# A change to a kernel

A Trainium2 kernel in Tile. Each change is traced through the code before it is run; then its result is given, and at the end why.

## The inputs

The reference program's inputs, by name, type and shape:

~~~text
L0_attn_x: float32 [8, 1024, 256]
L0_attn_w_qkv: float32 [768, 256]
L0_attn_w_proj: float32 [256, 256]
L0_attn_b_proj: float32 [256]
L0_ffn_gate_w: float32 [16, 256]
L0_ffn_gate_b: float32 [16]
L0_ffn_We1: float32 [16, 256, 128]
L0_ffn_be1: float32 [16, 128]
L0_ffn_We2: float32 [16, 128, 256]
L0_ffn_be2: float32 [16, 256]
L0_ffn_We3: float32 [16, 256, 128]
L0_ffn_be3: float32 [16, 128]
L0_ffn_ws1: float32 [256, 256]
L0_ffn_bs1: float32 [256]
L0_ffn_ws2: float32 [256, 256]
L0_ffn_bs2: float32 [256]
L0_ffn_ws3: float32 [256, 256]
L0_ffn_bs3: float32 [256]
~~~

## The kernel

This version passes the check below. Lines that stand in the diff are not repeated here, as marked.

~~~python
from contextlib import ExitStack
# ... lines 2 to 10 stand in the diff
PSUM = bass.MemoryType.PSUM
P = 128
BIG = 3.0e38
LN_EPS = 1e-5
ATTN_EPS = 1.1920928955078125e-07
@with_exitstack
def macaron_kernel(
# ... lines 18 to 31 stand in the diff
    ws3: bass.AP,
    bs2: bass.AP,
    bcol: bass.AP,
    out: bass.AP,
# ... lines 36 to 43 stand in the diff
    TB = 512
    TPB = TB // P
# ... lines 46 to 113 stand in the diff
        out=headmask[:], in_=headmask[:], pattern=[[-HD, P // HD], [0, HD]],
        compare_op=ALU.is_ge, fill=0.0, base=0, channel_multiplier=1,
    )
    nc.gpsimd.affine_select(
        out=headmask[:], in_=headmask[:], pattern=[[HD, P // HD], [0, HD]],
# ... lines 119 to 184 stand in the diff
                nc.tensor.matmul(
                    pg[:, j, :], xnT[:, c, j * P : (j + 1) * P], gwT[:, c, :],
                    start=(c == 0), stop=(c == NC - 1),
                )
        sm = rp.tile([P, NT], F32, tag="sm", name=f"sm_{name}")
        pr = rp.tile([P, NT, E], F32, tag="pr", name=f"pr_{name}")
        nc.vector.tensor_reduce(sm[:], pg[:], axis=AX.X, op=ALU.max)
        nc.vector.tensor_tensor(
            pr[:], pg[:], sm[:].unsqueeze(2).to_broadcast([P, NT, E]), ALU.subtract
        )
        nc.scalar.activation(pr[:], pr[:], AF.Exp)
        nc.vector.tensor_reduce(sm[:], pr[:], axis=AX.X, op=ALU.add)
        nc.vector.reciprocal(sm[:], sm[:])
# ... lines 198 to 204 stand in the diff
        )
        pairs = sc.rearrange("p j (q two) -> p (j q) two", two=2)
        npair = NT * E // 2
        hi = rp.tile([P, npair], F32, tag="hi", name=f"hi_{name}")
        lo = rp.tile([P, npair], F32, tag="lo", name=f"lo_{name}")
        nc.vector.tensor_tensor(hi[:], pairs[:, :, 0], pairs[:, :, 1], ALU.max)
        nc.vector.tensor_tensor(lo[:], pairs[:, :, 0], pairs[:, :, 1], ALU.min)
        hv = hi.rearrange("p (g two) -> p g two", two=2)
        lv = lo.rearrange("p (g two) -> p g two", two=2)
        gs = rp.tile([P, NT, NG], F32, tag="gs", name=f"gs_{name}")
        g2 = rp.tile([P, NT * NG], F32, tag="g2", name=f"g2_{name}")
        l2 = rp.tile([P, NT * NG], F32, tag="l2", name=f"l2_{name}")
        gsv = gs.rearrange("p j g -> p (j g)")
        nc.vector.tensor_tensor(l2[:], lv[:, :, 0], lv[:, :, 1], ALU.max)
        nc.vector.tensor_tensor(g2[:], hv[:, :, 0], hv[:, :, 1], ALU.min)
# ... lines 220 to 427 stand in the diff
    import numpy as _np
    import concourse.bacc as _bacc
    from concourse.bass_utils import run_bass_kernel_spmd as _run
# ... lines 431 to 454 stand in the diff
    arrays, args = {}, []
    for name, v in given.items():
        v = _np.ascontiguousarray(v)
        arrays[f"in_{name}_dram"] = v
        args.append(
            nc.dram_tensor(
                f"in_{name}_dram", v.shape, mybir.dt.from_np(v.dtype), kind="ExternalInput"
            ).ap()
        )
    args.append(nc.dram_tensor("out_0_dram", _SHAPE, F32, kind="ExternalOutput").ap())
    with tile.TileContext(nc) as tc:
        macaron_kernel(tc, *args)
    r = _run(nc, [arrays], core_ids=[0])
    return r.results[0]["out_0_dram"]
~~~

## The check

Each version is built for the chip and then run in the instruction-level simulator with its race detector on. The run must end, and the outputs must be finite and agree with the reference within bounds. A version can fail by a data race, a semaphore race, a deadlock, NaN or inf, wrong values, a read of memory that it has not written, or a refusal by the build. The simulator fills memory that was never written with NaN and refuses most reads of bytes that still belong to an earlier tile. Tile gives a tile its slot at its first write; tiles of one tag take their slots in the order in which the code first writes them, while other ready work may be reordered; a deadlock over slots is found when the kernel is built.

## Change 1, to the kernel above

~~~diff
--- before.py
+++ after.py
@@ -2,9 +2,13 @@
 import concourse.bass as bass
 import concourse.tile as tile
 from concourse import mybir
+from concourse.ap import dram_disjoint_views
 from concourse.masks import make_identity
 from concourse._compat import with_exitstack
 F32 = mybir.dt.float32
+I32 = mybir.dt.int32
+BF16 = mybir.dt.bfloat16
+U32 = mybir.dt.uint32
 AF = mybir.ActivationFunctionType
 ALU = mybir.AluOpType
 AX = mybir.AxisListType
@@ -18,14 +22,13 @@
     ctx: ExitStack,
     tc: tile.TileContext,
     x: bass.AP,
-    w_qkvT: bass.AP,
+    w_qkT: bass.AP,
+    w_v: bass.AP,
     w_projT: bass.AP,
     b_proj: bass.AP,
     gate_wT: bass.AP,
     gate_b: bass.AP,
-    we1: bass.AP,
-    we2: bass.AP,
-    we3: bass.AP,
+    wexp: bass.AP,
     be2: bass.AP,
     ws1: bass.AP,
     ws2: bass.AP,
@@ -36,8 +39,10 @@
 ):
     nc = tc.nc
     B, N, D = x.shape
-    E, _, INTER = we1.shape
+    E = wexp.shape[1]
+    WROW = wexp.shape[2]
     HD = 16
+    H = D // HD
     NT = N // P
     NC = D // P
     NS = ws1.shape[1] // P
@@ -46,68 +51,80 @@
     NB = N // TB
     NG = 4
     EPG = E // NG
-    EQ = 4
-    assert INTER == P and TB % P == 0
+    T = B * N
+    K = 2
+    RB = 256
+    NR = RB // P
+    NBLK = (K * T) // RB + E - 1
+    CAP = T + RB
+    VL = 8
+    NBP = -(-NBLK // VL) * VL
+    MB = T // RB
     const = ctx.enter_context(tc.tile_pool(name="const", bufs=1))
     wp = ctx.enter_context(tc.tile_pool(name="weights", bufs=1))
     xpool = ctx.enter_context(tc.tile_pool(name="xres", bufs=3))
-    xnp = ctx.enter_context(tc.tile_pool(name="xn", bufs=2))
-    fnp = ctx.enter_context(tc.tile_pool(name="ffn", bufs=2))
-    atp = ctx.enter_context(tc.tile_pool(name="attn", bufs=1))
-    zp = ctx.enter_context(tc.tile_pool(name="z", bufs=2))
-    hp = ctx.enter_context(tc.tile_pool(name="h", bufs=4))
-    rp = ctx.enter_context(tc.tile_pool(name="route", bufs=2))
+    big = ctx.enter_context(tc.tile_pool(name="big", bufs=3))
+    mid = ctx.enter_context(tc.tile_pool(name="mid", bufs=3))
+    rp = ctx.enter_context(tc.tile_pool(name="route", bufs=1))
     ps_h = ctx.enter_context(tc.tile_pool(name="ps_h", bufs=2, space=PSUM))
     ps_y = ctx.enter_context(tc.tile_pool(name="ps_y", bufs=2, space=PSUM))
     ps_m = ctx.enter_context(tc.tile_pool(name="ps_m", bufs=2, space=PSUM))
     x_v = x.rearrange("b (p j) d -> b p j d", p=P)
     out_v = out.rearrange("b (p j) d -> b p j d", p=P)
-    def load_x(b):
+    xs_d = tc.dram_tile([E * CAP, D], F32, name="xs_d")
+    ys_d = tc.dram_tile([NBLK * RB, D], F32, name="ys_d")
+    xk_d = [tc.dram_tile([P, NT, D], F32, name=f"xk_{b}") for b in range(B)]
+    xt_d = [tc.dram_tile([P, NC, N], F32, name=f"xt_{b}") for b in range(B)]
+    xs_views = dram_disjoint_views(xs_d, B * NT * K + E)
+    def load_x(b, src, pieces=1):
         xt = xpool.tile([P, NT, D], F32, tag="x", name=f"x_{b}")
-        nc.sync.dma_start(out=xt[:], in_=x_v[b])
+        n = NT // pieces
+        for i in range(pieces):
+            nc.sync.dma_start(
+                out=xt[:, i * n : (i + 1) * n, :], in_=src[:, i * n : (i + 1) * n, :]
+            )
         return xt
-    xs = {0: load_x(0)}
+    xs = {0: load_x(0, x_v[0], 4)}
     gwT = wp.tile([P, NC, E], F32, name="gwT")
     nc.sync.dma_start(out=gwT[:], in_=gate_wT.rearrange("(c p) e -> p c e", p=P))
     gb = const.tile([P, E], F32, name="gb")
     nc.sync.dma_start(out=gb[:], in_=gate_b.partition_broadcast(P))
-    bc = const.tile([P, 2 * E + 2 * NS], F32, name="bc")
+    bc = const.tile([P, 2 * NS], F32, name="bc")
     nc.sync.dma_start(out=bc[:], in_=bcol)
-    b2 = const.tile([P, D], F32, name="b2")
-    nc.gpsimd.memset(b2[:], 0.0)
-    nc.sync.dma_start(out=b2[0:E, :], in_=be2)
-    nc.sync.dma_start(out=b2[E : E + 1, :], in_=bs2)
-    bpj = const.tile([P, D], F32, name="bpj")
-    nc.sync.dma_start(out=bpj[:], in_=b_proj.partition_broadcast(P))
     ws1_sb = wp.tile([P, NC, NS * P], F32, name="ws1_sb")
     ws3_sb = wp.tile([P, NC, NS * P], F32, name="ws3_sb")
     ws2_sb = wp.tile([P, NS, D], F32, name="ws2_sb")
     nc.scalar.dma_start(out=ws1_sb[:], in_=ws1.rearrange("(c p) i -> p c i", p=P))
     nc.scalar.dma_start(out=ws3_sb[:], in_=ws3.rearrange("(c p) i -> p c i", p=P))
     nc.scalar.dma_start(out=ws2_sb[:], in_=ws2.rearrange("(s p) d -> p s d", p=P))
-    w1_sb, w3_sb, w2_sb = [], [], []
-    for g in range(E // EQ):
-        es = slice(g * EQ, (g + 1) * EQ)
-        for kept, name, src, pat in (
-            (w1_sb, "w1", we1, "e (c p) i -> p e c i"),
-            (w3_sb, "w3", we3, "e (c p) i -> p e c i"),
-            (w2_sb, "w2", we2, "e (c p) d -> p e c d"),
-        ):
-            inner = src.shape[2]
-            t = wp.tile([P, EQ, src.shape[1] // P, inner], F32, name=f"{name}_{g}")
-            nc.scalar.dma_start(out=t[:], in_=src[es].rearrange(pat, p=P))
-            kept.append(t)
-    wqkv_sb = wp.tile([P, NC, 3 * D], F32, name="wqkv_sb")
+    hb2 = const.tile([P, D], F32, name="hb2")
+    nc.sync.dma_start(out=hb2[:], in_=bs2.partition_broadcast(P))
+    nc.vector.tensor_scalar(hb2[:], hb2[:], 0.5, None, ALU.mult)
+    bpj = const.tile([P, D], F32, name="bpj")
+    nc.sync.dma_start(out=bpj[:], in_=b_proj.partition_broadcast(P))
+    xs[1] = load_x(1, x_v[1])
+    wall = wp.tile([P, E, WROW], F32, name="wall")
+    b2all = wp.tile([P, E, D], F32, name="b2all")
+    wqk_sb = wp.tile([P, NC, 2 * D], F32, name="wqk_sb")
+    wv_sb = wp.tile([P, NC, D], F32, name="wv_sb")
     wproj_sb = wp.tile([P, NC, D], F32, name="wproj_sb")
-    nc.sync.dma_start(out=wqkv_sb[:], in_=w_qkvT.rearrange("(c p) f -> p c f", p=P))
-    nc.sync.dma_start(out=wproj_sb[:], in_=w_projT.rearrange("(c p) f -> p c f", p=P))
+    def load_late_weights():
+        for g in range(4):
+            es = slice(g * E // 4, (g + 1) * E // 4)
+            nc.sync.dma_start(out=wall[:, es, :], in_=wexp[:, es, :])
+            nc.sync.dma_start(out=b2all[:, es, :], in_=be2[es].partition_broadcast(P))
+        nc.sync.dma_start(out=wqk_sb[:], in_=w_qkT.rearrange("(c p) f -> p c f", p=P))
+        nc.sync.dma_start(out=wv_sb[:], in_=w_v.rearrange("(c p) f -> p c f", p=P))
+        nc.sync.dma_start(out=wproj_sb[:], in_=w_projT.rearrange("(c p) f -> p c f", p=P))
     ident = const.tile([P, P], F32, name="ident")
     make_identity(nc, ident[:])
     eps_ln = const.tile([P, 1], F32, name="eps_ln")
     nc.gpsimd.memset(eps_ln[:], LN_EPS)
     rev = const.tile([P, E], F32, name="rev")
+    eoff = const.tile([P, E], F32, name="eoff")
     for e in range(E):
         nc.gpsimd.memset(rev[:, e : e + 1], float(E - e))
+        nc.gpsimd.memset(eoff[:, e : e + 1], float(e * CAP))
     headmask = const.tile([P, P // HD, HD], F32, name="headmask")
     nc.gpsimd.memset(headmask[:], 1.0)
     nc.gpsimd.affine_select(
@@ -119,66 +136,88 @@
         compare_op=ALU.is_ge, fill=0.0, base=HD - 1, channel_multiplier=-1,
     )
     mask2d = headmask.rearrange("p h d -> p (h d)")
-    caug = []
-    for i in range(2):
-        t = const.tile([P, NT, P], F32, name=f"caug_{i}")
-        nc.gpsimd.memset(t[:], 0.0)
-        nc.gpsimd.memset(t[:, :, E : E + 1], 1.0)
-        caug.append(t)
-    def layernorm_T(xt, xnT, name):
-        mv = rp.tile([P, NT, 2], F32, tag="mv", name=f"mv_{name}")
+    ones = const.tile([P, P], F32, name="ones")
+    nc.gpsimd.memset(ones[:], 1.0)
+    nlow = const.tile([P, P], F32, name="nlow")
+    nc.gpsimd.memset(nlow[:], -1.0)
+    nc.gpsimd.affine_select(
+        out=nlow[:], in_=nlow[:], pattern=[[-1, P]], compare_op=ALU.is_ge, fill=0.0,
+        base=0, channel_multiplier=1,
+    )
+    scanm = const.tile([P, E, NT], F32, name="scanm")
+    nc.gpsimd.memset(scanm[:], 1.0)
+    nc.gpsimd.memset(scanm[:, :, 0:1], 0.0)
+    iblk = const.tile([P, NBP], F32, name="iblk")
+    nc.gpsimd.iota(
+        iblk[:], pattern=[[1, NBP]], base=0, channel_multiplier=0,
+        allow_small_or_imprecise_dtypes=True,
+    )
+    imb = const.tile([P, MB], F32, name="imb")
+    nc.gpsimd.iota(
+        imb[:], pattern=[[RB, MB]], base=0, channel_multiplier=0,
+        allow_small_or_imprecise_dtypes=True,
+    )
+    def layernorm(xt, name):
+        mv = rp.tile([P, NT, 2], F32, tag="mv", name=f"mv_{name}", bufs=2)
         for j in range(NT):
             st = rp.tile([P, 6], F32, tag="st", name=f"st_{name}_{j}", bufs=4)
             nc.vector.bn_stats(out=st[:], in_=xt[:, j, :])
             nc.vector.bn_aggr(out=mv[:, j, :], in_=st[:])
-            if j == NT // 2 - 1:
-                yield
-        rstd = rp.tile([P, NT], F32, tag="rstd", name=f"rstd_{name}")
+        rstd = rp.tile([P, NT], F32, tag="rstd", name=f"rstd_{name}", bufs=2)
         nc.scalar.activation(rstd[:], mv[:, :, 1], AF.Sqrt, bias=eps_ln[:])
         nc.vector.reciprocal(rstd[:], rstd[:])
-        yield
+        nmr = rp.tile([P, NT], F32, tag="nmr", name=f"nmr_{name}", bufs=2)
+        nc.vector.scalar_tensor_tensor(nmr[:], mv[:, :, 0], -1.0, rstd[:], ALU.mult, ALU.mult)
+        xn = big.tile([P, NT, D], F32, tag="xn", name=f"xn_{name}", bufs=2)
+        for j in range(NT):
+            nc.scalar.activation(
+                xn[:, j, :], xt[:, j, :], AF.Identity, bias=nmr[:, j : j + 1],
+                scale=rstd[:, j : j + 1],
+            )
+        return xn
+    def transposed(xn, name):
+        xnT = big.tile([P, NC, N], F32, tag="xnT", name=f"xnT_{name}", bufs=3)
         for nb in range(NB):
-            xn = xnp.tile([P, TPB, D], F32, tag="xn", name=f"xn_{name}_{nb}")
-            for t in range(TPB):
-                j = nb * TPB + t
-                nc.vector.tensor_scalar(
-                    xn[:, t, :], xt[:, j, :], mv[:, j, 0:1], rstd[:, j : j + 1],
-                    ALU.subtract, ALU.mult,
-                )
             for c in range(NC):
                 pt = ps_m.tile([P, TPB, P], F32, tag="m", name=f"pt_{name}_{nb}_{c}")
                 for t in range(TPB):
-                    nc.tensor.transpose(pt[:, t, :], xn[:, t, c * P : (c + 1) * P], ident[:])
+                    nc.tensor.transpose(
+                        pt[:, t, :], xn[:, nb * TPB + t, c * P : (c + 1) * P], ident[:]
+                    )
                 nc.scalar.copy(
                     xnT[:, c, nb * TB : (nb + 1) * TB], pt.rearrange("p t n -> p (t n)")
                 )
-                yield
-    def pick_first_max(vals, n, name):
+        return xnT
+    def pick_first_max(vals, n, name, oh):
         mx = rp.tile([P, NT], F32, tag=f"mx{n}", name=f"mx_{name}")
         nc.vector.tensor_reduce(mx[:], vals, axis=AX.X, op=ALU.max)
-        oh = rp.tile([P, NT, n], F32, tag=f"oh{n}", name=f"oh_{name}", bufs=3)
-        nc.vector.tensor_tensor(
-            oh[:], vals, mx[:].unsqueeze(2).to_broadcast([P, NT, n]), ALU.is_equal
-        )
-        nc.vector.tensor_tensor(
-            oh[:], oh[:], rev[:, E - n : E].unsqueeze(1).to_broadcast([P, NT, n]), ALU.mult
-        )
-        nc.vector.tensor_reduce(mx[:], oh[:], axis=AX.X, op=ALU.max)
-        nc.vector.tensor_tensor(
-            oh[:], oh[:], mx[:].unsqueeze(2).to_broadcast([P, NT, n]), ALU.is_equal
-        )
-        return oh
-    def pick_top2(vals, n, name):
-        oh1 = pick_first_max(vals[:], n, f"{name}a")
+        nc.vector.tensor_tensor(
+            oh, vals, mx[:].unsqueeze(2).to_broadcast([P, NT, n]), ALU.is_equal
+        )
+        nc.vector.tensor_tensor(
+            oh, oh, rev[:, E - n : E].unsqueeze(1).to_broadcast([P, NT, n]), ALU.mult
+        )
+        nc.vector.tensor_reduce(mx[:], oh, axis=AX.X, op=ALU.max)
+        nc.vector.tensor_tensor(
+            oh, oh, mx[:].unsqueeze(2).to_broadcast([P, NT, n]), ALU.is_equal
+        )
+    def pick_top2(vals, n, name, oh1, oh2):
+        pick_first_max(vals, n, f"{name}a", oh1)
         rest = rp.tile([P, NT, n], F32, tag=f"rest{n}", name=f"rest_{name}")
-        nc.vector.scalar_tensor_tensor(rest[:], oh1[:], -BIG, vals[:], ALU.mult, ALU.add)
-        oh2 = pick_first_max(rest[:], n, f"{name}b")
-        nc.vector.tensor_tensor(oh1[:], oh1[:], oh2[:], ALU.add)
-        return oh1
-    n_prep = [0]
-    def ffn_prepare(xt, name, res):
-        xnT = fnp.tile([P, NC, N], F32, tag="xnT", name=f"xnT_{name}")
-        yield from layernorm_T(xt, xnT, name)
+        nc.vector.scalar_tensor_tensor(rest[:], oh1, -BIG, vals, ALU.mult, ALU.add)
+        pick_first_max(rest[:], n, f"{name}b", oh2)
+    class Route:
+        pass
+    def new_route(which):
+        r = Route()
+        r.oh = rp.tile([P, B * NT, K, E], BF16, tag="oh", name=f"oh_{which}")
+        r.row = rp.tile([P, B * NT, K], F32, tag="row", name=f"row_{which}")
+        r.cw = rp.tile([P, B * NT, K], F32, tag="cw", name=f"cw_{which}", bufs=2)
+        r.base = rp.tile([P, E], F32, tag="base", name=f"base_{which}", bufs=2)
+        nc.gpsimd.tensor_copy(r.base[:], eoff[:])
+        return r
+    def route(r, which, b, xnT):
+        name = f"{which}_{b}"
         pg = ps_m.tile([P, NT, E], F32, tag="m", name=f"pg_{name}")
         for j in range(NT):
             for c in range(NC):
@@ -198,7 +237,6 @@
         nc.vector.tensor_tensor(
             pr[:], pr[:], sm[:].unsqueeze(2).to_broadcast([P, NT, E]), ALU.mult
         )
-        yield
         sc = rp.tile([P, NT, E], F32, tag="sc", name=f"sc_{name}")
         nc.vector.tensor_tensor(
             sc[:], pr[:], gb[:].unsqueeze(1).to_broadcast([P, NT, E]), ALU.add
@@ -220,208 +258,412 @@
         nc.vector.tensor_tensor(g2[:], g2[:], l2[:], ALU.max)
         nc.vector.tensor_tensor(gsv, hv[:, :, 0], hv[:, :, 1], ALU.max)
         nc.vector.tensor_tensor(gsv, gsv, g2[:], ALU.add)
-        keep = pick_top2(gs, NG, f"g_{name}")
-        yield
-        nc.vector.tensor_scalar(keep[:], keep[:], BIG, -BIG, ALU.mult, ALU.add)
+        ka = rp.tile([P, NT, NG], F32, tag="ka", name=f"ka_{name}")
+        kb = rp.tile([P, NT, NG], F32, tag="kb", name=f"kb_{name}")
+        pick_top2(gs[:], NG, f"g_{name}", ka[:], kb[:])
+        nc.vector.tensor_tensor(ka[:], ka[:], kb[:], ALU.add)
+        nc.vector.tensor_scalar(ka[:], ka[:], BIG, -BIG, ALU.mult, ALU.add)
         scv = sc.rearrange("p j (g e) -> p (j g) e", e=EPG)
         nc.vector.tensor_tensor(
             scv, scv,
-            keep.rearrange("p j g -> p (j g)").unsqueeze(2).to_broadcast([P, NT * NG, EPG]),
+            ka.rearrange("p j g -> p (j g)").unsqueeze(2).to_broadcast([P, NT * NG, EPG]),
             ALU.add,
         )
-        top = pick_top2(sc, E, f"e_{name}")
-        yield
-        ca = caug[n_prep[0] % 2]
-        n_prep[0] += 1
-        nc.vector.tensor_tensor(ca[:, :, 0:E], top[:], pr[:], ALU.mult)
-        half = fnp.tile([P, NT, E], F32, tag="half", name=f"half_{name}")
-        nc.vector.tensor_scalar(half[:], ca[:, :, 0:E], 0.5, None, ALU.mult)
-        cT = fnp.tile([P, NT, P], F32, tag="cT", name=f"cT_{name}")
+        js = slice(b * NT, (b + 1) * NT)
+        oh = r.oh[:, js]
+        pick_top2(sc[:], E, f"e_{name}", oh[:, :, 0, :], oh[:, :, 1, :])
+        sel = rp.tile([P, E, NT], F32, tag="sel", name=f"sel_{name}")
+        cum = rp.tile([P, E, NT], F32, tag="cum", name=f"cum_{name}")
+        nc.vector.tensor_tensor(
+            sel.rearrange("p e j -> p j e"), oh[:, :, 0, :], oh[:, :, 1, :], ALU.add
+        )
+        nc.vector.tensor_tensor_scan(
+            cum.rearrange("p e j -> p (e j)"), scanm.rearrange("p e j -> p (e j)"),
+            sel.rearrange("p e j -> p (e j)"), 0.0, ALU.mult, ALU.add,
+        )
+        pr_ = ps_m.tile([P, E * NT + E], F32, tag="m", name=f"prk_{name}")
+        nc.tensor.matmul(
+            pr_[:, 0 : E * NT], nlow[:], sel.rearrange("p e j -> p (e j)"),
+            start=True, stop=False,
+        )
+        nc.tensor.matmul(
+            pr_[:, 0 : E * NT], ones[:], cum.rearrange("p e j -> p (e j)"),
+            start=False, stop=True,
+        )
+        nc.tensor.matmul(
+            pr_[:, E * NT : E * NT + E], ones[:], cum[:, :, NT - 1], start=True, stop=True
+        )
+        rk = rp.tile([P, E, NT], F32, tag="rk", name=f"rk_{name}")
+        nc.vector.tensor_tensor(
+            rk[:], pr_[:, 0 : E * NT].rearrange("p (e j) -> p e j", j=NT),
+            r.base[:].unsqueeze(2).to_broadcast([P, E, NT]), ALU.add,
+        )
+        nc.vector.tensor_tensor(
+            r.base[:], r.base[:], pr_[:, E * NT : E * NT + E], ALU.add
+        )
+        tmp = rp.tile([P, NT, K, E], F32, tag="tmp", name=f"tmp_{name}")
+        nc.vector.tensor_tensor(
+            tmp[:], oh,
+            rk.rearrange("p e j -> p j e").unsqueeze(2).to_broadcast([P, NT, K, E]),
+            ALU.mult,
+        )
+        nc.vector.tensor_reduce(r.row[:, js, :], tmp[:], axis=AX.X, op=ALU.add)
+        rowi = rp.tile([P, NT, K], I32, tag="rowi", name=f"rowi_{name}", bufs=2)
+        nc.vector.tensor_copy(rowi[:], r.row[:, js, :])
+        tmp2 = rp.tile([P, NT, K, E], F32, tag="tmp", name=f"tmp2_{name}")
+        nc.vector.tensor_tensor(
+            tmp2[:], oh, pr[:].unsqueeze(2).to_broadcast([P, NT, K, E]), ALU.mult
+        )
+        nc.vector.tensor_reduce(r.cw[:, js, :], tmp2[:], axis=AX.X, op=ALU.add)
+        nc.vector.tensor_scalar(r.cw[:, js, :], r.cw[:, js, :], 0.5, None, ALU.mult)
+        return rowi
+    def dispatch(b, xn, rowi):
+        for j in range(NT):
+            for k in range(K):
+                v = xs_views[(b * NT + j) * K + k]
+                nc.gpsimd.indirect_dma_start(
+                    out=v[:, :],
+                    out_offset=bass.IndirectOffsetOnAxis(ap=rowi[:, j, k : k + 1], axis=0),
+                    in_=xn[:, j, :], in_offset=None,
+                )
+    def block_map(r, which):
+        cnt = rp.tile([P, E], F32, tag="cnt", name=f"cnt_{which}")
+        nc.vector.tensor_tensor(cnt[:], r.base[:], eoff[:], ALU.subtract)
+        last = rp.tile([1, E], I32, tag="last", name=f"last_{which}")
+        nc.vector.tensor_copy(last[:], r.base[0:1, :])
+        zeros = big.tile([P, NR, D], F32, tag="wc", name=f"zeros_{which}", bufs=2)
+        nc.gpsimd.memset(zeros[:], 0.0)
+        for e0 in range(0, E, VL):
+            _, lv = nc.values_load_multi_w_load_instructions(
+                last[0:1, e0 : e0 + VL], engines=[mybir.EngineType.SP],
+                min_val=0, max_val=E * CAP - RB,
+                skip_runtime_bounds_check_because="counts of rows are at most all tokens",
+            )
+            for e in range(e0, e0 + VL):
+                v = xs_views[B * NT * K + e]
+                nc.sync.dma_start(
+                    out=v[bass.ds(lv[e - e0], RB), :].rearrange("(p s) d -> p s d", s=NR),
+                    in_=zeros[:],
+                )
+        big_ = mid.tile([P, E, MB], F32, tag="u1", bufs=4, name=f"nbt_{which}")
+        nc.vector.tensor_tensor(
+            big_[:], cnt[:].unsqueeze(2).to_broadcast([P, E, MB]),
+            imb[:].unsqueeze(1).to_broadcast([P, E, MB]), ALU.is_gt,
+        )
+        nb_ = rp.tile([P, E], F32, tag="nb", name=f"nb_{which}")
+        nc.vector.tensor_reduce(nb_[:], big_[:], axis=AX.X, op=ALU.add)
+        end = rp.tile([P, E], F32, tag="end", name=f"end_{which}")
+        nc.vector.tensor_tensor_scan(end[:], ones[:, 0:E], nb_[:], 0.0, ALU.mult, ALU.add)
+        cmp_ = big.tile([1, NBP, E], F32, tag="kq", bufs=1, name=f"cmp_{which}")
+        nc.vector.tensor_tensor(
+            cmp_[:], iblk[0:1, :].unsqueeze(2).to_broadcast([1, NBP, E]),
+            end[0:1, :].unsqueeze(1).to_broadcast([1, NBP, E]), ALU.is_ge,
+        )
+        ev = rp.tile([1, NBP], F32, tag="ev", name=f"ev_{which}")
+        rv = rp.tile([1, NBP], F32, tag="rv", name=f"rv_{which}")
+        ok = rp.tile([1, NBP], F32, tag="ok", name=f"ok_{which}")
+        nc.vector.tensor_reduce(ev[:], cmp_[:], axis=AX.X, op=ALU.add)
+        nc.vector.tensor_tensor(
+            cmp_[:], cmp_[:], nb_[0:1, :].unsqueeze(1).to_broadcast([1, NBP, E]), ALU.mult
+        )
+        nc.vector.tensor_reduce(rv[:], cmp_[:], axis=AX.X, op=ALU.add)
+        nc.vector.tensor_scalar(ok[:], ev[:], float(E), float(RB), ALU.is_lt, ALU.mult)
+        nc.vector.tensor_scalar(ev[:], ev[:], float(E - 1), None, ALU.min)
+        nc.vector.tensor_tensor(rv[:], iblk[0:1, :], rv[:], ALU.subtract)
+        nc.vector.tensor_tensor(rv[:], rv[:], ok[:], ALU.mult)
+        r.emap = rp.tile([1, NBP], I32, tag="emap", name=f"emap_{which}", bufs=2)
+        nc.vector.tensor_copy(r.emap[:], ev[:])
+        nc.vector.scalar_tensor_tensor(rv[:], ev[:], float(CAP), rv[:], ALU.mult, ALU.add)
+        r.rmap = rp.tile([1, NBP], I32, tag="rmap", name=f"rmap_{which}", bufs=2)
+        nc.vector.tensor_copy(r.rmap[:], rv[:])
+        shift = rp.tile([P, E], F32, tag="shift", name=f"shift_{which}", bufs=2)
+        nc.vector.tensor_tensor(shift[:], end[:], nb_[:], ALU.subtract)
+        nc.vector.scalar_tensor_tensor(
+            shift[:], shift[:], float(RB), eoff[:], ALU.mult, ALU.subtract
+        )
+        r.shift = shift
+        r.ypos = rp.tile([P, B * NT, K], I32, tag="ypos", name=f"ypos_{which}", bufs=2)
+    def out_rows(r, which, b):
+        js = slice(b * NT, (b + 1) * NT)
+        tmp = rp.tile([P, NT * K, E], F32, tag="tmp", name=f"tmpy_{which}_{b}")
+        nc.vector.tensor_tensor(
+            tmp[:], r.oh[:, js].rearrange("p j k e -> p (j k) e"),
+            r.shift[:].unsqueeze(1).to_broadcast([P, NT * K, E]), ALU.mult,
+        )
+        yp = rp.tile([P, NT * K], F32, tag="yp", name=f"yp_{which}_{b}")
+        nc.vector.tensor_reduce(yp[:], tmp[:], axis=AX.X, op=ALU.add)
+        nc.vector.tensor_tensor(
+            r.ypos[:, js, :].rearrange("p j k -> p (j k)"), yp[:],
+            r.row[:, js, :].rearrange("p j k -> p (j k)"), ALU.add,
+        )
+    def blocks(r, which):
+        evals, rvals = {}, {}
+        st = {}
+        def load(i):
+            if i % VL == 0:
+                _, evals[i // VL] = nc.values_load_multi_w_load_instructions(
+                    r.emap[0:1, i : i + VL], engines=[mybir.EngineType.Pool],
+                    min_val=0, max_val=E - 1,
+                    skip_runtime_bounds_check_because="block_map clamps it",
+                )
+                _, rvals[i // VL] = nc.values_load_multi_w_load_instructions(
+                    r.rmap[0:1, i : i + VL], engines=[mybir.EngineType.SP],
+                    min_val=0, max_val=E * CAP - RB,
+                    skip_runtime_bounds_check_because="block_map clamps it",
+                )
+            ev, rv = evals[i // VL][i % VL], rvals[i // VL][i % VL]
+            xg = mid.tile([P, NR, D], F32, tag="u1", name=f"xg_{which}_{i}", bufs=4)
+            nc.sync.dma_start(
+                out=xg[:], in_=xs_d[bass.ds(rv, RB), :].rearrange("(p s) d -> p s d", s=NR)
+            )
+            wc = big.tile([P, WROW], F32, tag="wc", name=f"wc_{which}_{i}", bufs=2)
+            nc.gpsimd.tensor_copy(wc[:].unsqueeze(1), wall[:, bass.ds(ev, 1), :])
+            b2c = mid.tile([P, D], F32, tag="b2c", name=f"b2c_{which}_{i}", bufs=2)
+            nc.gpsimd.tensor_copy(b2c[:].unsqueeze(1), b2all[:, bass.ds(ev, 1), :])
+            st[i] = (xg, wc, b2c)
+        def first(i):
+            xg, wc, b2c = st[i]
+            pt = ps_m.tile([P, NC, RB], F32, tag="m", name=f"pxg_{which}_{i}")
+            for s in range(NR):
+                for c in range(NC):
+                    nc.tensor.transpose(
+                        pt[:, c, s * P : (s + 1) * P], xg[:, s, c * P : (c + 1) * P], ident[:]
+                    )
+            xgT = mid.tile([P, NC, RB], F32, tag="u2", name=f"xgT_{which}_{i}", bufs=3)
+            nc.scalar.copy(xgT[:], pt[:])
+            p1 = ps_h.tile([P, RB], F32, tag="p1", name=f"q1_{which}_{i}")
+            p3 = ps_h.tile([P, RB], F32, tag="p3", name=f"q3_{which}_{i}")
+            for pt_, o in ((p1, 0), (p3, NC * P)):
+                for c in range(NC):
+                    nc.tensor.matmul(
+                        pt_[:], wc[:, o + c * P : o + (c + 1) * P], xgT[:, c, :],
+                        start=(c == 0), stop=(c == NC - 1),
+                    )
+            h = mid.tile([P, RB], F32, tag="hb", name=f"hb_{which}_{i}", bufs=2)
+            o = 2 * NC * P + D
+            nc.scalar.activation(h[:], p1[:], AF.Silu, bias=wc[:, o : o + 1])
+            nc.vector.scalar_tensor_tensor(
+                h[:], p3[:], wc[:, o + 1 : o + 2], h[:], ALU.add, ALU.mult
+            )
+            st[i] = (h, wc, b2c)
+        def second(i):
+            h, wc, b2c = st.pop(i)
+            py = ps_y.tile([P, NR, D], F32, tag="y", name=f"qy_{which}_{i}")
+            for s in range(NR):
+                nc.tensor.matmul(
+                    py[:, s, :], h[:, s * P : (s + 1) * P],
+                    wc[:, 2 * NC * P : 2 * NC * P + D], start=True, stop=True,
+                )
+            yo = mid.tile([P, NR, D], F32, tag="u3", name=f"yo_{which}_{i}", bufs=2)
+            nc.vector.tensor_tensor(
+                yo[:], py[:], b2c[:].unsqueeze(1).to_broadcast([P, NR, D]), ALU.add
+            )
+            nc.sync.dma_start(
+                out=ys_d[i * RB : (i + 1) * RB, :].rearrange("(p s) d -> p s d", s=NR),
+                in_=yo[:],
+            )
+        for i in range(NBLK):
+            load(i)
+            first(i)
+            if i >= 1:
+                second(i - 1)
+            if i < B:
+                out_rows(r, which, i)
+            yield
+        second(NBLK - 1)
+    def shared_units(xt, xnT, name):
         for nb in range(NB):
-            pt = ps_m.tile([P, TPB, P], F32, tag="m", name=f"pc_{name}_{nb}")
-            for t in range(TPB):
-                nc.tensor.transpose(pt[:, t, :], ca[:, nb * TPB + t, :], ident[:])
-            nc.scalar.copy(cT[:, nb * TPB : (nb + 1) * TPB, :], pt[:])
-            yield
-        res["xnT"], res["half"], res["cT"] = xnT, half, cT
-    def gated(xnT, nb, w1, w3, b1, b3, name):
-        cols = slice(nb * TB, (nb + 1) * TB)
-        p1 = ps_h.tile([P, TB], F32, tag="p1", name=f"p1_{name}")
-        p3 = ps_h.tile([P, TB], F32, tag="p3", name=f"p3_{name}")
-        for pt, w in ((p1, w1), (p3, w3)):
-            for c in range(NC):
-                nc.tensor.matmul(
-                    pt[:], w(c), xnT[:, c, cols], start=(c == 0), stop=(c == NC - 1)
-                )
-        h = hp.tile([P, TB], F32, tag="h", name=f"h_{name}")
-        nc.scalar.activation(h[:], p1[:], AF.Silu, bias=b1)
-        nc.vector.scalar_tensor_tensor(h[:], p3[:], b3, h[:], ALU.add, ALU.mult)
-        return h
-    def shared_unit(xt, r, nb, name):
-        hs = [
-            gated(
-                r["xnT"], nb,
-                lambda c, s=s: ws1_sb[:, c, s * P : (s + 1) * P],
-                lambda c, s=s: ws3_sb[:, c, s * P : (s + 1) * P],
-                bc[:, 2 * E + s : 2 * E + s + 1],
-                bc[:, 2 * E + NS + s : 2 * E + NS + s + 1],
-                f"{name}_s{s}",
-            )
-            for s in range(NS)
-        ]
-        def finish():
+            cols = slice(nb * TB, (nb + 1) * TB)
+            hs = []
+            for s in range(NS):
+                p1 = ps_h.tile([P, TB], F32, tag="p1", name=f"p1_{name}_{nb}_{s}")
+                p3 = ps_h.tile([P, TB], F32, tag="p3", name=f"p3_{name}_{nb}_{s}")
+                for pt, w in ((p1, ws1_sb), (p3, ws3_sb)):
+                    for c in range(NC):
+                        nc.tensor.matmul(
+                            pt[:], w[:, c, s * P : (s + 1) * P], xnT[:, c, cols],
+                            start=(c == 0), stop=(c == NC - 1),
+                        )
+                h = mid.tile([P, TB], F32, tag="u2", name=f"hs_{name}_{nb}_{s}", bufs=3)
+                nc.scalar.activation(h[:], p1[:], AF.Silu, bias=bc[:, s : s + 1])
+                nc.vector.scalar_tensor_tensor(
+                    h[:], p3[:], bc[:, NS + s : NS + s + 1], h[:], ALU.add, ALU.mult
+                )
+                hs.append(h)
+                yield
             for t0 in range(0, TPB, 2):
-                py = ps_y.tile([P, 2, D], F32, tag="y", name=f"py_{name}_{t0}")
+                py = ps_y.tile([P, 2, D], F32, tag="y", name=f"py_{name}_{nb}_{t0}")
                 for t in (t0, t0 + 1):
-                    o = py[:, t - t0, :]
                     for s in range(NS):
                         nc.tensor.matmul(
-                            o, hs[s][:, t * P : (t + 1) * P], ws2_sb[:, s, :],
-                            start=(s == 0), stop=False,
+                            py[:, t - t0, :], hs[s][:, t * P : (t + 1) * P], ws2_sb[:, s, :],
+                            start=(s == 0), stop=(s == NS - 1),
                         )
-                    nc.tensor.matmul(o, r["cT"][:, nb * TPB + t, :], b2[:], start=False, stop=True)
                 j = nb * TPB + t0
                 nc.vector.scalar_tensor_tensor(
                     xt[:, j : j + 2, :], py[:], 0.5, xt[:, j : j + 2, :], ALU.mult, ALU.add
                 )
-        return finish
-    def expert_unit(xt, r, nb, e, name):
-        g, k = e // EQ, e % EQ
-        h = gated(
-            r["xnT"], nb,
-            lambda c: w1_sb[g][:, k, c, :],
-            lambda c: w3_sb[g][:, k, c, :],
-            bc[:, e : e + 1], bc[:, E + e : E + e + 1], name,
-        )
-        def finish():
-            for t0 in range(0, TPB, 2):
-                py = ps_y.tile([P, 2, D], F32, tag="y", name=f"py_{name}_{t0}")
-                for t in (t0, t0 + 1):
-                    nc.tensor.matmul(
-                        py[:, t - t0, :], h[:, t * P : (t + 1) * P], w2_sb[g][:, k, 0, :],
-                        start=True, stop=True,
-                    )
-                for t in (t0, t0 + 1):
-                    j = nb * TPB + t
-                    nc.vector.scalar_tensor_tensor(
-                        xt[:, j, :], py[:, t - t0, :], r["half"][:, j, e : e + 1], xt[:, j, :],
-                        ALU.mult, ALU.add,
-                    )
-        return finish
+                yield
+    def combine(r, which, b, xt):
+        for j in range(NT):
+            g = mid.tile([P, K, D], F32, tag="u1", name=f"g_{which}_{b}_{j}", bufs=4)
+            for k in range(K):
+                nc.gpsimd.indirect_dma_start(
+                    out=g[:, k, :], out_offset=None, in_=ys_d[:, :],
+                    in_offset=bass.IndirectOffsetOnAxis(
+                        ap=r.ypos[:, b * NT + j, k : k + 1], axis=0
+                    ),
+                )
+            for k in range(K):
+                nc.vector.scalar_tensor_tensor(
+                    xt[:, j, :], g[:, k, :], r.cw[:, b * NT + j, k : k + 1], xt[:, j, :],
+                    ALU.mult, ALU.add,
+                )
+            yield
+    def add_bias(xt, bias):
+        nc.gpsimd.tensor_tensor(
+            xt[:], xt[:], bias[:].unsqueeze(1).to_broadcast([P, NT, D]), ALU.add
+        )
     def attention(b, xt):
-        xnT = atp.tile([P, NC, N], F32, tag="axnT", name=f"axnT_{b}")
-        yield from layernorm_T(xt, xnT, f"a{b}")
-        nc.gpsimd.tensor_tensor(
-            xt[:], xt[:], bpj[:].unsqueeze(1).to_broadcast([P, NT, D]), ALU.add
-        )
-        kk = atp.tile([P, NT, D], F32, tag="kk", name=f"kk_{b}")
-        vv = atp.tile([P, NT, NC, P + 2], F32, tag="vv", name=f"vv_{b}")
-        nc.gpsimd.memset(vv[:, :, :, P : P + 2], 1.0)
+        axn = layernorm(xt, f"a{b}")
+        add_bias(xt, bpj)
+        axnT = transposed(axn, f"a{b}")
+        yield
+        kq = big.tile([P, NT, 2 * D], F32, tag="kq", name=f"kq_{b}", bufs=1)
         for j in range(NT):
-            pk = ps_m.tile([P, 2 * D], F32, tag="m", name=f"pk_{b}_{j}")
+            pk = ps_h.tile([P, 2 * D], F32, tag="p1", name=f"pk_{b}_{j}")
             for c in range(NC):
                 nc.tensor.matmul(
-                    pk[:], xnT[:, c, j * P : (j + 1) * P], wqkv_sb[:, c, D : 3 * D],
+                    pk[:], axnT[:, c, j * P : (j + 1) * P], wqk_sb[:, c, :],
                     start=(c == 0), stop=(c == NC - 1),
                 )
-            nc.scalar.activation(kk[:, j, :], pk[:, 0:D], AF.Relu)
-            nc.scalar.copy(
-                vv[:, j, :, 0:P], pk[:, D : 2 * D].rearrange("p (c d) -> p c d", d=P)
-            )
+            nc.scalar.activation(kq[:, j, :], pk[:], AF.Relu)
             yield
-        qT = atp.tile([P, NC, N], F32, tag="qT", name=f"qT_{b}")
-        for c2 in range(NC):
-            for nb in range(NB):
-                pq = ps_m.tile([P, TB], F32, tag="m", name=f"pq_{b}_{c2}_{nb}")
-                for c in range(NC):
-                    nc.tensor.matmul(
-                        pq[:], wqkv_sb[:, c, c2 * P : (c2 + 1) * P],
-                        xnT[:, c, nb * TB : (nb + 1) * TB],
-                        start=(c == 0), stop=(c == NC - 1),
-                    )
-                nc.scalar.activation(qT[:, c2, nb * TB : (nb + 1) * TB], pq[:], AF.Relu)
-                yield
-        cm = atp.tile([P, NC, P], F32, tag="cm", name=f"cm_{b}")
-        km = atp.tile([P, NC, P], F32, tag="km", name=f"km_{b}")
-        ks = atp.tile([P, NC], F32, tag="ks", name=f"ks_{b}")
+        ks = mid.tile([P, D], F32, tag="b2c", name=f"ks_{b}", bufs=2)
+        nc.vector.tensor_reduce(
+            ks[:], kq[:, :, D : 2 * D].rearrange("p j d -> p d j"), axis=AX.X, op=ALU.add
+        )
+        pks = ps_y.tile([P, D], F32, tag="y", name=f"pks_{b}")
+        nc.tensor.matmul(pks[:], ones[:], ks[:], start=True, stop=True)
+        ksb = mid.tile([P, D], F32, tag="b2c", name=f"ksb_{b}", bufs=2)
+        nc.scalar.copy(ksb[:], pks[:])
+        gs = big.tile([P, NC, D], F32, tag="wc", name=f"gsum_{b}", bufs=2)
         for c in range(NC):
-            pc = ps_m.tile([P, P + 2], F32, tag="m", name=f"pcx_{b}_{c}")
+            pgs = ps_h.tile([P, D], F32, tag="p3", name=f"pgs_{b}_{c}")
             for j in range(NT):
                 nc.tensor.matmul(
-                    pc[:], kk[:, j, c * P : (c + 1) * P], vv[:, j, c, :],
+                    pgs[:], axn[:, j, c * P : (c + 1) * P], kq[:, j, D : 2 * D],
                     start=(j == 0), stop=(j == NT - 1),
                 )
-            nc.vector.tensor_tensor(cm[:, c, :], pc[:, 0:P], mask2d, ALU.mult)
-            nc.vector.tensor_copy(ks[:, c : c + 1], pc[:, P : P + 1])
-            nc.vector.tensor_scalar(km[:, c, :], mask2d, ks[:, c : c + 1], None, ALU.mult)
+            nc.scalar.copy(gs[:, c, :], pgs[:])
             yield
-        oT = atp.tile([P, NC, N], F32, tag="oT", name=f"oT_{b}")
-        for nb in range(NB):
+        den = rp.tile([P, NT, H], F32, tag="den", name=f"den_{b}")
+        qs = big.tile([P, NT, D], F32, tag="xn", name=f"qs_{b}", bufs=2)
+        nc.vector.tensor_tensor(
+            qs[:], kq[:, :, 0:D], ksb[:].unsqueeze(1).to_broadcast([P, NT, D]), ALU.mult
+        )
+        nc.vector.tensor_reduce(
+            den[:], qs.rearrange("p j (h d) -> p j h d", d=HD), axis=AX.X, op=ALU.add
+        )
+        nc.vector.tensor_scalar(den[:], den[:], ATTN_EPS, None, ALU.add)
+        nc.vector.reciprocal(den[:], den[:])
+        nc.vector.tensor_tensor(
+            qs.rearrange("p j (h d) -> p (j h) d", d=HD),
+            kq[:, :, 0:D].rearrange("p j (h d) -> p j h d", d=HD),
+            den[:].unsqueeze(3).to_broadcast([P, NT, H, HD]), ALU.mult,
+        )
+        cm = mid.tile([P, NC, P], F32, tag="hb", name=f"cm_{b}", bufs=2)
+        for c2 in range(NC):
+            pcx = ps_h.tile([P, P], F32, tag="p3", name=f"pcx_{b}_{c2}")
             for c in range(NC):
-                cols = slice(nb * TB, (nb + 1) * TB)
-                pd = ps_m.tile([P, TB], F32, tag="m", name=f"pd_{b}_{c}_{nb}")
-                nc.tensor.matmul(pd[:], km[:, c, :], qT[:, c, cols], start=True, stop=True)
-                z = zp.tile([P, TB], F32, tag="z", name=f"z_{b}_{c}_{nb}")
-                nc.vector.tensor_scalar(z[:], pd[:], ATTN_EPS, None, ALU.add)
-                nc.vector.reciprocal(z[:], z[:])
-                po = ps_m.tile([P, TB], F32, tag="m", name=f"po_{b}_{c}_{nb}")
-                nc.tensor.matmul(po[:], cm[:, c, :], qT[:, c, cols], start=True, stop=True)
-                nc.vector.tensor_tensor(oT[:, c, cols], po[:], z[:], ALU.mult)
-                yield
+                nc.tensor.matmul(
+                    pcx[:], wv_sb[:, c, c2 * P : (c2 + 1) * P],
+                    gs[:, c, c2 * P : (c2 + 1) * P], start=(c == 0), stop=(c == NC - 1),
+                )
+            nc.vector.tensor_tensor(cm[:, c2, :], pcx[:], mask2d, ALU.mult)
+        mm = big.tile([P, NC, D], F32, tag="wc", name=f"mm_{b}", bufs=2)
+        for c2 in range(NC):
+            pm = ps_y.tile([P, D], F32, tag="y", name=f"pm_{b}_{c2}")
+            nc.tensor.matmul(pm[:], cm[:, c2, :], wproj_sb[:, c2, :], start=True, stop=True)
+            nc.scalar.copy(mm[:, c2, :], pm[:])
+        yield
+        qT = transposed(qs, f"q{b}")
+        yield
         for j in range(0, NT, 2):
-            pp = ps_m.tile([P, 2, D], F32, tag="m", name=f"pp_{b}_{j}")
+            pp = ps_y.tile([P, 2, D], F32, tag="y", name=f"pp_{b}_{j}")
             for t in range(2):
                 for c in range(NC):
                     nc.tensor.matmul(
-                        pp[:, t, :], oT[:, c, (j + t) * P : (j + t + 1) * P], wproj_sb[:, c, :],
+                        pp[:, t, :], qT[:, c, (j + t) * P : (j + t + 1) * P], mm[:, c, :],
                         start=(c == 0), stop=(c == NC - 1),
                     )
             nc.vector.tensor_tensor(xt[:, j : j + 2, :], pp[:], xt[:, j : j + 2, :], ALU.add)
             yield
-    ready = {}
-    pending = [None]
-    def flush():
-        if pending[0] is not None:
-            pending[0]()
-            pending[0] = None
-    def experts(b, which, beside, steps):
-        r, xt = ready.pop((b, which)), xs[b]
-        for nb in range(NB):
-            for e in range(-1, E):
-                name = f"f{which}_{b}_{nb}_{e + 1}"
-                if e < 0:
-                    fin = shared_unit(xt, r, nb, name)
-                else:
-                    fin = expert_unit(xt, r, nb, e, name)
-                flush()
-                pending[0] = fin
-                for _ in range(steps):
-                    next(beside, None)
-        for _ in beside:
-            pass
-    def first_prepare(b):
-        ready[b, 0] = r = {}
-        yield from ffn_prepare(xs[b], f"p0_{b}", r)
+    def prepare(r, which, b, res):
+        xt = xs[b]
+        xn = layernorm(xt, f"f{which}_{b}")
+        add_bias(xt, hb2)
+        yield
+        xnT = transposed(xn, f"f{which}_{b}")
+        res[b] = xnT
+        yield
+        rowi = route(r, which, b, xnT)
+        yield
+        dispatch(b, xn, rowi)
+        yield
+    def run(*gens):
+        live = list(gens)
+        while live:
+            for g in list(live):
+                if next(g, StopIteration) is StopIteration:
+                    live.remove(g)
+    LATE = 2
+    xnTs = {}
+    r0 = new_route(0)
+    run(prepare(r0, 0, 0, xnTs))
+    load_late_weights()
+    for b in range(B):
+        gens = []
+        if b + 2 < B:
+            xs[b + 2] = load_x(b + 2, x_v[b + 2])
+        if b + 1 < B:
+            gens.append(prepare(r0, 0, b + 1, xnTs))
+        if b < B - LATE:
+            gens.append(shared_units(xs[b], xnTs.pop(b), f"s0_{b}"))
+        run(*gens)
+        if b < B - LATE:
+            nc.sync.dma_start(out=xk_d[b][:], in_=xs.pop(b)[:])
+    block_map(r0, 0)
+    run(shared_units(xs[B - 2], xnTs.pop(B - 2), f"s0_{B - 2}"))
+    nc.sync.dma_start(out=xk_d[B - 2][:], in_=xs.pop(B - 2)[:])
+    run(blocks(r0, 0))
+    late = shared_units(xs[B - 1], xnTs.pop(B - 1), f"s0_{B - 1}")
+    r1 = new_route(1)
     def middle(b):
+        yield from combine(r0, 0, b, xs[b])
         yield from attention(b, xs[b])
-        ready[b, 1] = r = {}
-        yield from ffn_prepare(xs[b], f"p1_{b}", r)
-    xs[1] = load_x(1)
-    for _ in first_prepare(0):
-        pass
-    experts(0, 0, first_prepare(1), 1)
+        yield from prepare(r1, 1, b, xnTs)
+        if b < B - 1:
+            nc.sync.dma_start(out=xk_d[b][:], in_=xs.pop(b)[:])
+            nc.sync.dma_start(out=xt_d[b][:], in_=xnTs.pop(b)[:])
+    xs[0] = load_x(0, xk_d[0])
     for b in range(B):
-        if b + 2 < B:
-            xs[b + 2] = load_x(b + 2)
-        if b + 1 < B:
-            experts(b + 1, 0, middle(b), 2)
-        if b + 2 < B:
-            experts(b, 1, first_prepare(b + 2), 1)
-        elif b + 1 < B:
-            experts(b, 1, middle(b + 1), 2)
-        else:
-            experts(b, 1, iter(()), 1)
-        flush()
+        if b + 1 < B - 1:
+            xs[b + 1] = load_x(b + 1, xk_d[b + 1])
+        run(middle(b), *([late] if b == 0 else []))
+    block_map(r1, 1)
+    run(shared_units(xs[B - 1], xnTs.pop(B - 1), f"s1_{B - 1}"))
+    run(blocks(r1, 1))
+    order = [B - 1, *range(B - 1)]
+    for n, b in enumerate(order):
+        gens = []
+        if b < B - 1:
+            xs[b] = load_x(b, xk_d[b])
+            xnT = big.tile([P, NC, N], F32, tag="xnT", name=f"xnTr_{b}", bufs=3)
+            nc.sync.dma_start(out=xnT[:], in_=xt_d[b][:])
+            gens.append(shared_units(xs[b], xnT, f"s1_{b}"))
+        gens.append(combine(r1, 1, b, xs[b]))
+        run(*gens)
         nc.sync.dma_start(out=out_v[b], in_=xs.pop(b)[:])
 _SHAPE = (8, 1024, 256)
 def kernel(**inputs):
@@ -431,24 +673,31 @@
     a = {k: _np.asarray(v) for k, v in inputs.items()}
     f = lambda n: a["L0_ffn_" + n]
     E, NS = f("be1").shape[0], f("bs1").shape[0] // P
-    bcol = _np.concatenate(
-        [f("be1").T, f("be3").T, f("bs1").reshape(NS, P).T, f("bs3").reshape(NS, P).T], axis=1
+    D = f("We1").shape[1]
+    by_chunk = lambda w: w.reshape(E, D // P, P, P).transpose(2, 0, 1, 3).reshape(P, E, -1)
+    wexp = _np.concatenate(
+        [
+            by_chunk(f("We1")), by_chunk(f("We3")), f("We2").transpose(1, 0, 2),
+            f("be1").T[:, :, None], f("be3").T[:, :, None],
+        ],
+        axis=2,
     )
+    bcol = _np.concatenate([f("bs1").reshape(NS, P).T, f("bs3").reshape(NS, P).T], axis=1)
+    w_qkv = a["L0_attn_w_qkv"]
     given = {
         "x": a["L0_attn_x"],
-        "w_qkvT": a["L0_attn_w_qkv"].T,
+        "w_qkT": w_qkv[: 2 * D].T,
+        "w_v": w_qkv[2 * D :].T,
         "w_projT": a["L0_attn_w_proj"].T,
         "b_proj": a["L0_attn_b_proj"],
         "gate_wT": f("gate_w").T,
         "gate_b": f("gate_b"),
-        "we1": f("We1"),
-        "we2": f("We2"),
-        "we3": f("We3"),
+        "wexp": wexp,
         "be2": f("be2"),
         "ws1": f("ws1"),
         "ws2": f("ws2"),
         "ws3": f("ws3"),
-        "bs2": f("bs2").reshape(1, -1),
+        "bs2": f("bs2"),
         "bcol": bcol,
     }
     nc = _bacc.Bacc("TRN2", target_bir_lowering=False, num_devices=1)
~~~

### Trace

1. Hunks in order.
- Imports: `dram_disjoint_views`, `I32`, `BF16`, `U32`.
- Arguments: `w_qkT`, `w_v`, `wexp` replace `w_qkvT`, `we1..3`.
- Setup: constants `RB`, `CAP`, `NBLK`, `VL`; pools `big`, `mid`; DRAM tiles `xs_d`, `ys_d`, `xk_d`, `xt_d`; weights `wall`, `b2all`.
- Constants: `ones`, `nlow`, `scanm`, `iblk`, `imb`, `eoff`.
- Layernorm split into `layernorm` and `transposed`; top-2 writes caller's slices.
- `route`: ranks by matmul; `dispatch`: scatter.
- `block_map`, `out_rows`, `blocks`: tokens sorted by expert, register-addressed.
- `shared_units`, `combine`, `attention` rewritten; new driver; host arrays repacked.

2. Sizes. `pairs` then `(g two)` gives EPG = 4, so E = 16. B=8, NT=8, NC=2, T=8192, NBLK = 64+15 = 79, NBP = 80, CAP = 8448, MB = 32. `WROW` = 256+256+256+2 = 770. `first` reads w1 at 0, w3 at `NC*P`=256; `second` reads w2 at 512; biases sit at 768 and 769. This matches the host concatenation.

3. SBUF in bytes, taking NS = 2 (`u2` with three slots suits it).
- const: 64+32+1024+1024+512+32+64+64+512+512+512+512+320+128 = 5312.
- weights: 128+6144+49280+16384+4096+2048+2048 = 80128.
- xres: 24576.
- big: xn 16384, xnT 24576, wc 2×3104, kq 16384 = 63552.
- mid: u1 8192, u2 6144, u3 4096, hb 2048, b2c 2048 = 22528.
- route: `oh` 4096, `ypos` 1024, `cw` 1024, `tmp` 1024, maps 1280, the rest 7520, about 15968.
The sum is 212064. The Trainium skill gives about 208 KiB usable, so about 800 bytes remain. It fits, tightly, under that NS.

4. PSUM: p1 and p3 with two slots each, y two, m two: 8 banks. `pt [P,NC,RB]` and `pk [P,2*D]` are 512 fp32, one bank each.

5. Does the third matmul in `pr_` spoil the first group? It has `start=True` in the same bank, on columns 128 to 143. The Trainium skill says such a start clears bits, not data, and the first group ended at `start=False, stop=True`. Its sums stay.

6. Ranks. `nlow[k,p]` is -1 for k ≥ p. `ones` times `cum` gives all selections through j, and the minus term removes column j's partitions k ≥ p. The result is an exclusive rank. `scanm` is 0 at j=0, so the scan restarts per expert. Rows stay below 135168, exact in fp32. `oh` in BF16 holds 0, 1 or at most 16, all exact; the reductions write fp32.

7. Is every row of `xs_d` written before a block reads it? Expert e holds cnt rows; `block_map` writes zeros over the next 256 rows at `last[e]`. A block reads up to ceil(cnt/256)*256 ≤ cnt+255. For an unused block, `ok` = 0 and `ev` is clamped to 15, so it reads rows 15*CAP to +255; tokens plus zeros cover them even with cnt = 0. The largest zero write starts at 15*CAP+8192 = E*CAP-RB, inside the tensor and the stated `max_val`.

8. Are the disjoint views a race? Within a round, ranks are unique and zero rows lie past the tokens, so rows differ. Across rounds, view 5 may hit rows that view 7 wrote. Between them stand the reads `xs_d[bass.ds(rv, RB), :]`, whose register addresses span the tensor. Round 0 writes precede those reads and round 1 writes follow them. The ordering is transitive provided whole-tensor reads are tracked against views; that helper's body is not printed.

9. Block mapping. `nb_` counts multiples of 256 below cnt, a ceiling. `cmp_` counts ended experts; `rv` becomes the local block times 256, plus `ev*CAP`. Sum of ceilings is at most 79, so NBLK suffices. `shift` turns e*CAP+rank into the output row. Every `ys_d` row is written by blocks 0 to 78, and `combine` comes later. Registers: `emap` is loaded on Pool and used by `nc.gpsimd.tensor_copy`; `rmap` on SP and used by `nc.sync`. At i=72 the load takes columns 72 to 79, within NBP.

10. Slots in `blocks`: at i=2 `load` wants slots of `wc` and `b2c` from i=0. `second(0)` ran at i=1, so both are released. `h` of i and i+1 live together in two slots. Last trip: `second(78)` follows the loop.

11. `x` tag, three slots. At b=0 tiles 0, 1, 2 are live; at b=1 tile 3 takes slot 0 after the store to `xk_d[0]`. At b=5 tiles 5, 6, 7. In the middle loop 7, b, b+1. Closed by `xs.pop(b)` at each iteration's end.

12. `xnT`, three slots. Tiles 6 and 7 remain; `shared_units` of 6 finishes before `blocks`. Middle(0) writes axnT, qT, then the new xnT. `late` yields 8 times and `combine` yields 8 times before attention, so tile 7's reads are written before its slot is wanted.

13. One-slot route tags: `r0.oh` and `r0.row` are last read by `out_rows` in `blocks(r0, 0)`, before `r1` writes. `cw` and `ypos` outlive the round but have two slots. `kq` lent to `cmp_` is released within `block_map`.

14. Attention. `gs` is XᵀK, `pcx` is VᵀK per chunk (dv by dk), masked, `mm` = cmᵀ Wproj. `qs` is q divided by its denominator, and `pp` = qs·mm. This equals the former product. `wv_sb` chunks contract over input features, as needed.

15. A suspicious operand: out is `qs.rearrange("p j (h d) -> p (j h) d")`, [P,128,16], while inputs are [P,8,16,16]. Counts and element order agree, and j and h of `kq[:, :, 0:D]` cannot merge (steps 512 and 16). Whether the builder compares shapes or counts is not shown; as executed the values are right.

16. Residuals: `hb2` is half `bs2`, shared adds 0.5, and `cw` is halved; expert bias is added in `yo` before weighting. `layernorm` reads before `add_bias` writes the same tile, an order Tile tracks. Rounding differs slightly, so a near-tie route could flip, as a small risk.

17. Weighing. The riskiest new access is the register-addressed read of `xs_d`; the zero writes at `last[e]` close it for unwritten rows. Remaining doubts include the margin of about 800 bytes and the shape form in step 15. No line traced leads to a certain failure, so a pass is expected.

Verdict before the run: it passes the check (chance of passing: 71 in 100).

### Result

The version passed the check. It also gave the right result on a Trainium2 chip.

## Why change 1 passed

A near version produced NaN or inf:

~~~text
NonfiniteError: xs_d_84 has 49408 nan elements, 75.390625%
~~~

From that version to this one:

~~~diff
--- before.py
+++ after.py
@@ -57,5 +57,5 @@
     NR = RB // P
     NBLK = (K * T) // RB + E - 1
-    CAP = T
+    CAP = T + RB
     VL = 8
     NBP = -(-NBLK // VL) * VL
@@ -76,5 +76,5 @@
     xk_d = [tc.dram_tile([P, NT, D], F32, name=f"xk_{b}") for b in range(B)]
     xt_d = [tc.dram_tile([P, NC, N], F32, name=f"xt_{b}") for b in range(B)]
-    xs_views = dram_disjoint_views(xs_d, B * NT * K)
+    xs_views = dram_disjoint_views(xs_d, B * NT * K + E)
     def load_x(b, src, pieces=1):
         xt = xpool.tile([P, NT, D], F32, tag="x", name=f"x_{b}")
@@ -330,4 +330,20 @@
         cnt = rp.tile([P, E], F32, tag="cnt", name=f"cnt_{which}")
         nc.vector.tensor_tensor(cnt[:], r.base[:], eoff[:], ALU.subtract)
+        last = rp.tile([1, E], I32, tag="last", name=f"last_{which}")
+        nc.vector.tensor_copy(last[:], r.base[0:1, :])
+        zeros = big.tile([P, NR, D], F32, tag="wc", name=f"zeros_{which}", bufs=2)
+        nc.gpsimd.memset(zeros[:], 0.0)
+        for e0 in range(0, E, VL):
+            _, lv = nc.values_load_multi_w_load_instructions(
+                last[0:1, e0 : e0 + VL], engines=[mybir.EngineType.SP],
+                min_val=0, max_val=E * CAP - RB,
+                skip_runtime_bounds_check_because="counts of rows are at most all tokens",
+            )
+            for e in range(e0, e0 + VL):
+                v = xs_views[B * NT * K + e]
+                nc.sync.dma_start(
+                    out=v[bass.ds(lv[e - e0], RB), :].rearrange("(p s) d -> p s d", s=NR),
+                    in_=zeros[:],
+                )
         big_ = mid.tile([P, E, MB], F32, tag="u1", bufs=4, name=f"nbt_{which}")
         nc.vector.tensor_tensor(
@@ -346,4 +362,5 @@
         ev = rp.tile([1, NBP], F32, tag="ev", name=f"ev_{which}")
         rv = rp.tile([1, NBP], F32, tag="rv", name=f"rv_{which}")
+        ok = rp.tile([1, NBP], F32, tag="ok", name=f"ok_{which}")
         nc.vector.tensor_reduce(ev[:], cmp_[:], axis=AX.X, op=ALU.add)
         nc.vector.tensor_tensor(
@@ -351,7 +368,8 @@
         )
         nc.vector.tensor_reduce(rv[:], cmp_[:], axis=AX.X, op=ALU.add)
+        nc.vector.tensor_scalar(ok[:], ev[:], float(E), float(RB), ALU.is_lt, ALU.mult)
         nc.vector.tensor_scalar(ev[:], ev[:], float(E - 1), None, ALU.min)
         nc.vector.tensor_tensor(rv[:], iblk[0:1, :], rv[:], ALU.subtract)
-        nc.vector.tensor_scalar(rv[:], rv[:], float(RB), float(CAP - RB), ALU.mult, ALU.min)
+        nc.vector.tensor_tensor(rv[:], rv[:], ok[:], ALU.mult)
         r.emap = rp.tile([1, NBP], I32, tag="emap", name=f"emap_{which}", bufs=2)
         nc.vector.tensor_copy(r.emap[:], ev[:])
~~~

The easiest place to break is the gather `xs_d[bass.ds(rv, RB), :]`. It always takes 256 rows, while an expert's token count is seldom a multiple of 256. `dispatch` writes only token rows, and the simulator fills unwritten memory with NaN.

The near version's message fits: 49408 is 75.390625% of 65536, one 256 by 256 block. That is 193 NaN rows beside 63 written ones. The message does not name the block, but 63 written rows mean the part-filled end of an expert's tokens. An unused block could meet such an end only by rereading expert 15's last block, which a used block reads earlier in the loop.

The new lines close both. `block_map` writes `zeros` over the 256 rows from `last[e]`, where expert e's tokens end. A used block reads at most 255 rows past them. For an unused block, `ok` is 0, so `rv` becomes `ev*CAP` with `ev` clamped to 15. It rereads expert 15's first block, covered even at a count of 0. The old formula let unused blocks walk on through expert 15's region, clamped only at `CAP - RB`, past what one zeroed block would cover.

`CAP = T + RB` makes room: the largest zero write starts at 15*8448+8192 = 134912 and ends at 135168, the tensor's end. The 16 added views separate these writes from the scatters. The deciding rule, NaN in unwritten memory, is the check's; the message confirms it for this gather.

The trace in hindsight. Step 7 decided it, covering both the part-filled and the unused block. Step 11 is false where it says "at each iteration's end": the first loop's pop stands under `if b < B - LATE`, so only for b = 0 to 5. Tile 6 is popped after `block_map`, tile 7 stays, and the middle loop pops inside `middle`. Its live sets still fit three slots. Step 3's sum recounts to 212064 bytes, about 800 below the usable space of about 208 KiB; the build's acceptance settles the fit. Step 8 rested on the unprinted body of `dram_disjoint_views`; the run reported no race. Step 15's operand shape form is settled: the build took it.

To carry over. When a change sorts tokens into per-expert regions and reads them back in fixed-size blocks, check that every row of a part-filled block and of an unused block has a writer, and that the padding fits each region.
